# A change to a kernel

A Trainium2 kernel in raw Bass. Each change is traced through the code before it is run; then its result is given, and at the end why.

## The inputs

From the reference program:

~~~python
kernel_name = 'mk_macaron_d1_jaxref_r4_0c7779'
~~~

The reference program's inputs, by name, type and shape:

~~~text
L0_attn_x: float32 [4, 1024, 256]
L0_attn_W_dq: float32 [256, 64]
L0_attn_W_uq: float32 [64, 256]
L0_attn_W_dkv: float32 [256, 64]
L0_attn_W_uk: float32 [64, 256]
L0_attn_W_uv: float32 [64, 256]
L0_attn_W_o: float32 [256, 256]
L0_ffn_gate_weight: float32 [8, 256]
L0_ffn_gate_up_proj: float32 [8, 512, 256]
L0_ffn_down_proj: float32 [8, 256, 256]
L0_ffn_similarity_matrix: float32 [8, 8]
~~~

## The kernel

This version passes the check below. Parts that the changes do not touch are left out, as marked.

~~~python
from contextlib import ExitStack
import concourse.bass as bass
from concourse import mybir
F32 = mybir.dt.float32
F32R = mybir.dt.float32r
BF16 = mybir.dt.bfloat16
F16 = mybir.dt.float16
I32 = mybir.dt.int32
ALU = mybir.AluOpType
ACT = mybir.ActivationFunctionType
AX_X = mybir.AxisListType.X
P = 128
B, S, D = 4, 1024, 256
N = B * S
NT = N // P
DC = D // P
E = 8
EP = P // 4
F = 256
EW = 2 * F + D
# ... lines 21 to 24 left out
H, DK, DL = 16, 16, 64
HG = 4
# ... lines 27 to 33 left out
PARTS = 3
# ... lines 35 to 42 left out
ST_BANKS = 3
AHEAD = 11
READER_LATENCY = 1000
def wait(eng, sem, value):
    if not isinstance(value, int) or value > 0:
        eng.wait_ge(sem, value)
def hold(eng, sem, value, T):
    wait(eng, sem, value)
    if not isinstance(value, int):
        eng.sem_inc(T.holds_passed[eng.engine], 1)
class Chain:
    def __init__(self, eng, sem):
        self.eng, self.sem, self.n = eng, sem, 0
    def link(self, ins):
        self.n += 1
        ins.then_inc(self.sem, 1)
        self.eng.wait_ge(self.sem, self.n)
class Mem:
    def __init__(self, nc, ctx, tag):
        self.nc, self.ctx, self.tag = nc, ctx, tag
    def sb(self, name, shape, dt=F32):
        return self.ctx.enter_context(self.nc.sbuf_tensor(f"{self.tag}_{name}", shape, dt))
    def ps(self, name, shape, dt=F32):
        return self.ctx.enter_context(self.nc.psum_tensor(f"{self.tag}_{name}", shape, dt))
    def sem(self, name):
        return self.ctx.enter_context(self.nc.semaphore(f"{self.tag}_{name}"))
# ... lines 69 to 97 stand in the diff
        ln = LayerNorm(nc, T, M)
        CH = NT // U
        raw, inv = M.sb("raw", [P, 2, U, H, OW]), M.sb("inv", [P, 2, U, H])
        att = M.sb("att", [P, 2, U, H, DK])
        aT = M.sb("aT", [P, U, DC, P])
        xn = M.sb("xn", [P, 2, U, D])
        xT = M.sb("xT", [P, DC, U, P])
        lT = M.sb("lT", [P, P])
        psA, psW, psT, psL = ([M.ps(f"{n}{i}", [P, 512]) for i in range(2)] for n in ("psA", "psW", "psT", "psL"))
        xn_stored = [M.sem(f"xn_stored{b}") for b in range(2)]
        xn_ready, t_done, xT_ready, l_done, l_copied = (M.sem(n) for n in ("xn_ready", "t_done", "xT_ready", "l_done", "l_copied"))
        xn_view = xn_dram.rearrange("(n p) d -> p n d", p=P)
        attended = o_dram is not None
        if attended:
            raw_loaded = [M.sem(f"raw_loaded{b}") for b in range(2)]
            inv_ready, att_ready, at_done, aT_ready, w_done, added = (
                M.sem(n) for n in ("inv_ready", "att_ready", "at_done", "aT_ready", "w_done", "added"))
            o_view = o_dram.rearrange("(n p) w -> p n w", p=P)
        block = ctx.enter_context(nc.Block())
        def row(c, s):
            return x[:, bass.ds(c * U + s, 1), :].rearrange("p a d -> p (a d)")
        def steps(eng, step):
            def has(c):
                return lambda d: not isinstance(c, int) or 0 <= c + d < CH
            for c in range(-2, 2):
                step(c, c % 2, has(c))
            with eng.Fori(1, CH // 2 - 1) as it:
                for b in range(2):
                    step(it * 2 + b, b, has(it))
            for c in range(CH - 2, CH + 2):
                step(c, c % 2, has(c))
        @block.sync
        def _(sp):
            def load(c, b):
                sp.dma_start(raw[:, b].rearrange("p n h w -> p n (h w)"), o_view[:, bass.ds(c * U, U), :]).then_inc(raw_loaded[b], 16)
            def step(c, b, has):
                if attended and has(4):
                    hold(sp, att_ready, c * U + (2 * U + U), T)
                    load(c + 4, b)
                if has(0):
                    hold(sp, xn_ready, c * U + U, T)
# ... lines 139 to 145 stand in the diff
                loads(sp, pair)
            if attended:
                for b in range(2):
                    load(b, b)
            for c in range(-2, 2):
                step(c, c % 2, lambda d: 0 <= c + d < CH)
            with sp.Fori(1, CH // 2 - 2) as it:
                for b in range(2):
# ... lines 154 to 159 stand in the diff
        def _(pool):
            def step(c, b, has):
                if attended and has(2):
                    a = c + 2
                    hold(pool, inv_ready, a + 1, T)
                    hold(pool, at_done, c * U + U, T)
# ... lines 166 to 173 stand in the diff
            def step(c, b, has):
                if attended and has(2):
                    dve.wait_ge(raw_loaded[b], (c // 2) * 16 + 32)
                    wait(dve, att_ready, c * U + U)
                    nc.vector.reciprocal(inv[:, b], raw[:, b, :, :, DK]).then_inc(inv_ready, 1)
                if not has(0):
                    return
                for s in range(U):
                    if attended:
# ... lines 183 to 185 left out
                        if s:
                            hold(dve, added, n, T)
                            ln.tile_stats(s - 1, x[:, bass.ds(n - 1, 1), :])
                    else:
# ... lines 190 to 192 left out
                        ln.tile_stats(s, x[:, bass.ds(c * U + s, 1), :])
                if attended:
                    hold(dve, added, c * U + U, T)
                    ln.tile_stats(U - 1, x[:, bass.ds(c * U + U - 1, 1), :])
# ... lines 197 to 205 left out
        def _(pe):
# ... lines 207 to 209 left out
            def project(c, s):
                n = c * U + s
                pe.wait_ge(aT_ready, n + 1)
                wait(pe, added, n - 1)
# ... lines 214 to 216 left out
            def turn_att(c, b, s):
                n = c * U + s
                pe.wait_ge(att_ready, n + 1)
                wait(pe, aT_ready, n - 1)
# ... lines 221 to 224 left out
            def turn(c, b, s):
                n = c * U + s
                pe.wait_ge(xn_ready, n + 1)
                wait(pe, xT_ready, n - 1)
# ... lines 229 to 231 left out
            def scores(c):
                pe.wait_ge(xT_ready, c * U + U)
                for k in range(DC):
                    for s in range(U):
                        ins = nc.tensor.matmul(psL[0][s * EP:(s + 1) * EP, 0:P], T.gateT[:, k, :], xT[:, k, s, :],
                                               start=(k == 0), stop=(k == DC - 1))
                ins.then_inc(l_done, 1)
            def turn_scores(c):
                pe.wait_ge(l_copied, c * 2 + 1)
                nc.tensor.transpose(psL[1][:, 0:P], lT[:], T.ident[:]).then_inc(l_done, 1)
            def step(c, b, has):
                if has(-2):
                    scores(c - 2)
                for s in range(U):
                    if attended and has(0):
                        project(c, s)
                    if attended and has(1):
                        turn_att(c + 1, 1 - b, s)
                    if has(-1):
                        turn(c - 1, 1 - b, s)
                    if has(-2) and s == 1:
# ... lines 253 to 255 left out
        def _(act):
            def step(c, b, has):
                if has(-2):
                    act.wait_ge(l_done, c * 2 - 3)
                    nc.scalar.copy(lT[:], psL[0][:, 0:P]).then_inc(l_copied, 1)
                for s in range(U):
                    if attended and has(1):
                        n = (c + 1) * U + s
                        act.wait_ge(at_done, n + 1)
                        wait(act, w_done, n + 1 - U)
                        nc.scalar.copy(aT[:, s], psA[s % 2][:, 0:D].rearrange("p (k t) -> p k t", k=DC)).then_inc(aT_ready, 1)
                    if has(-1):
                        n = (c - 1) * U + s
                        act.wait_ge(t_done, n + 1)
                        wait(act, l_done, c * 2 - 3)
                        nc.scalar.copy(xT[:, :, s, :], psT[s % 2][:, 0:D].rearrange("p (k t) -> p k t", k=DC)).then_inc(xT_ready, 1)
                    if has(-2) and s == 1:
                        act.wait_ge(l_done, c * 2 - 2)
                        nc.scalar.copy(logits[:, bass.ds((c - 2) * U, U), :],
# ... lines 275 to 282 stand in the diff
        M = Mem(nc, ctx, tag)
        shape = [P, NT, E]
        top = [M.sb(f"top{k}", [P, NT]) for k in range(TOPK)]
        choice = [M.sb(f"choice{k}", [P, NT]) for k in range(TOPK)]
        picked = M.sb("picked", [P, TOPK, NT, E])
        work = M.sb("work", [P, NT, E])
        rest = M.sb("rest", [P, NT, E])
        gap, expgap, den = (M.sb(n, [P, NT]) for n in ("gap", "expgap", "den"))
        primary, masked, unmasked = (M.sb(n, [P, E]) for n in ("primary", "masked", "unmasked"))
        sim, simw = M.sb("sim", [P, E, E]), M.sb("simw", [P, E, E])
        best, best_j, moved, emap = (M.sb(n, [P, E]) for n in ("best", "best_j", "moved", "emap"))
        target = M.sb("target", [P, SLOTC])
        routed = M.sb("routed", [P, SLOTC, E], BF16)
        big = M.sb("big", [P, SLOTC, E])
        upto = M.sb("upto", [P, SLOTC + 1, E])
        ones = M.sb("ones", [P, SLOTC])
        zeros = M.sb("zeros", [P, MT], F16)
        counts_i, tiles_i = M.sb("counts_i", [P, E], I32), M.sb("tiles_i", [P, E], I32)
        tiles, tiles_end, row0 = (M.sb(n, [P, E]) for n in ("tiles", "tiles_end", "row0"))
        place, place_i = M.sb("place", [P, SLOTC]), M.sb("place_i", [P, SLOTC], I32)
        lane_i, tile_i = M.sb("lane_i", [P, SLOTC], I32), M.sb("tile_i", [P, SLOTC], I32)
        lane, tile = M.sb("lane", [P, SLOTC], F16), M.sb("tile", [P, SLOTC], F16)
        ended = M.sb("ended", [P, MT, E])
        expert_f = M.sb("expert_f", [P, MT])
        CW = 8
        number16 = M.sb("number16", [P, P, CW], F16)
        lane_hot = M.sb("lane_hot", [P, 2, P, CW], F16)
# ... lines 310 to 339 stand in the diff
            v = nc.vector
            c.link(v.memset(ones[:], 1.0))
            c.link(v.memset(zeros[:], 0.0))
            c.link(v.memset(upto[:, 0, :], 0.0))
            src = logits
            for k in range(TOPK):
                c.link(v.tensor_reduce(top[k][:], src[:], AX_X, ALU.max))
                c.link(v.tensor_tensor(work[:], src[:], bc(top[k][:], 2, shape), ALU.not_equal))
                c.link(v.scalar_tensor_tensor(work[:], work[:], float(E), bc(iota_e, 1, shape), ALU.mult, ALU.add))
                c.link(v.tensor_reduce(choice[k][:], work[:], AX_X, ALU.min))
                ins = v.tensor_tensor(picked[:, k], bc(iota_e, 1, shape), bc(choice[k][:], 2, shape), ALU.is_equal)
                ins.then_inc(picked_ready, 1)
                dve.wait_ge(picked_ready, k + 1)
                if k == 0:
                    c.link(v.scalar_tensor_tensor(rest[:], picked[:, 0], -BIG, logits[:], ALU.mult, ALU.add))
                    src = rest
            v.tensor_tensor(gap[:], top[1][:], top[0][:], ALU.subtract).then_inc(gap_ready, 1)
            dve.wait_ge(counted, 1)
            c.link(v.tensor_reduce(primary[:], ps_count[:, 0:NT * E].rearrange("p (n e) -> p e n", e=E), AX_X, ALU.add))
            c.link(v.tensor_scalar(primary[:], primary[:], 1.0, None, ALU.min))
            v.tensor_scalar(unmasked[:], primary[:], -1.0, 1.0, ALU.mult, ALU.add)
            c.link(v.tensor_scalar(masked[:], primary[:], BIG, -BIG, ALU.mult, ALU.add))
            ee = [P, E, E]
            dve.wait_ge(T.w_loaded, T.N_W)
            c.link(v.tensor_tensor(sim[:], T.simb[:], bc(primary[:], 1, ee), ALU.mult))
            c.link(v.tensor_tensor(sim[:], sim[:], bc(masked[:], 1, ee), ALU.add))
            c.link(v.tensor_reduce(best[:], sim[:], AX_X, ALU.max))
            c.link(v.tensor_tensor(simw[:], sim[:], bc(best[:], 2, ee), ALU.not_equal))
            c.link(v.scalar_tensor_tensor(simw[:], simw[:], float(E), bc(iota_e, 1, ee), ALU.mult, ALU.add))
            c.link(v.tensor_reduce(best_j[:], simw[:], AX_X, ALU.min))
            c.link(v.scalar_tensor_tensor(moved[:], best[:], THRESHOLD, unmasked[:], ALU.is_ge, ALU.mult))
            c.link(v.tensor_tensor(best_j[:], best_j[:], iota_e, ALU.subtract))
            c.link(v.tensor_tensor(best_j[:], best_j[:], moved[:], ALU.mult))
            c.link(v.tensor_tensor(emap[:], best_j[:], iota_e, ALU.add))
            full = [P, SLOTC, E]
            c.link(v.tensor_tensor(big[:], picked[:].rearrange("p k n e -> p (k n) e"), bc(emap[:], 1, full), ALU.mult))
            c.link(v.tensor_reduce(target[:], big[:], AX_X, ALU.add))
            v.tensor_tensor(routed[:], bc(iota_e, 1, full), bc(target[:], 2, full), ALU.is_equal).then_inc(routed_ready, 1)
            dve.wait_ge(exp_ready, 1)
# ... lines 379 to 393 left out
            c.link(v.tensor_tensor_scan(tiles_end[:], ones[:, 0:E], tiles[:], 0.0, ALU.mult, ALU.add))
            c.link(v.tensor_tensor(row0[:], tiles_end[:], tiles[:], ALU.subtract))
            c.link(v.tensor_scalar(row0[:], row0[:], float(P), None, ALU.mult))
            c.link(v.tensor_tensor(big[:], upto[:, 0:SLOTC, :], before, ALU.add))
            c.link(v.tensor_tensor(big[:], big[:], bc(row0[:], 1, full), ALU.add))
            c.link(v.tensor_tensor(big[:], big[:], routed[:], ALU.mult))
# ... lines 400 to 405 left out
            def hot(r, b):
                cols = bass.ds(r * CW, CW)
                lanes, tiles_of = [P, P, CW], [P, MT, CW]
                wait(dve, hot_used, r - 1)
                v.tensor_tensor(tile_hot[:, b], number16[:, 0:MT], bc(tile[:, cols], 1, tiles_of),
                                ALU.is_equal).then_inc(hot_ready, 1)
                v.tensor_tensor(lane_hot[:, b], number16[:], bc(lane[:, cols], 1, lanes),
                                ALU.is_equal).then_inc(hot_ready, 1)
            dve.wait_ge(exp_ready, 2)
            table_steps(dve, hot)
            te = [P, MT, E]
            c.link(v.tensor_tensor(ended[:], bc(T.iota[:, 0:MT], 2, te), bc(tiles_end[:], 1, te), ALU.is_ge))
            c.link(v.tensor_reduce(expert_f[:], ended[:], AX_X, ALU.add))
            c.link(v.tensor_scalar(R.expert[:], expert_f[0:1, :], float(E - 1), None, ALU.min))
            dve.wait_ge(table_done, 1)
            found = ps_table[:, 0:MT]
            c.link(v.scalar_tensor_tensor(empty[:], found, 0.0, T.unused_row[:], ALU.is_equal, ALU.mult))
            c.link(v.scalar_tensor_tensor(R.slot[:], found, -1.0, empty[:], ALU.add, ALU.add))
            c.link(v.tensor_scalar(R.token[:], R.slot[:], N - 1, None, ALU.bitwise_and))
        @block.gpsimd
        def _(pool):
            def by_column(r, b):
                cols = bass.ds(r * CW, CW)
                hold(pool, hot_ready, r * 2 + 1, T)
# ... lines 430 to 447 stand in the diff
                pe.wait_ge(hot_ready, r * 2 + 2)
                pe.wait_ge(col_ready, r + 1)
                pe.wait_ge(number_ready, r + 1)
                for j in range(CW):
                    for number in (tile_col, tile_lane):
                        ins = nc.tensor.matmul(ps_table[:, 0:MT], lane_hot[:, b, :, j], number[:, b, :, j], start=False, stop=False)
                ins.then_inc(hot_used, 1)
            table_steps(pe, add)
            nc.tensor.matmul(ps_table[:, 0:MT], lane_hot[:, 1, :, 0], zeros[:], start=False, stop=True).then_inc(table_done, 1)
def phase_experts(nc, T, tag, R, W, xn_dram, y_dram):
    with ExitStack() as ctx:
        M = Mem(nc, ctx, tag)
        UT = 8
        ITS = MT // UT
        RING = 4
        index, target = M.sb("index", [P, UT], I32), M.sb("target", [P, UT], I32)
        xg = M.sb("xg", [P, RING, D])
        xT = [M.sb(f"xT{part}", [P, 2, DC, P], F32R) for part in range(2)]
        hT = [M.sb(f"hT{part}", [P, 2, DC, P], F32R) for part in range(2)]
# ... lines 467 to 469 left out
        psX, psH, psG, psY = ([M.ps(f"{n}{i}", [P, 512]) for i in range(2)] for n in ("psX", "psH", "psG", "psY"))
        x_loaded, y_stored = ([M.sem(f"{n}{i}") for i in range(RING)] for n in ("x_loaded", "y_stored"))
        index_ready, xt_done, xhigh_ready, xlow_ready, gu_done, sg_ready, hid_ready, ht_done, hhigh_ready, hlow_ready, y_done, \
            y_ready = (
                M.sem(n) for n in ("index_ready", "xt_done", "xhigh_ready", "xlow_ready", "gu_done", "sg_ready", "hid_ready",
                                   "ht_done", "hhigh_ready", "hlow_ready", "y_done", "y_ready"))
        block = ctx.enter_context(nc.Block())
        def steps(body, eng):
            body(0)
            with eng.Fori(1, ITS - 1) as it:
                body(it)
            body(ITS - 1)
        def some(t):
            return not isinstance(t, int) or 0 <= t < MT
        def chunks(ps):
            return ps[:, 0:D].rearrange("p (c t) -> p c t", c=DC)
        @block.gpsimd
        def _(pool):
            def indices(it, s):
                t, cols = it * UT + s, slice(s, s + RING)
                first = isinstance(it, int) and it == 0
                hold(pool, xt_done, t + 1 - RING, T)
                nc.gpsimd.tensor_copy(index[:, cols], R.token[:, bass.ds(t, RING)]).then_inc(index_ready, 1)
# ... lines 493 to 495 left out
            def places(it, s):
                for i in range(RING):
                    hold(pool, y_stored[i], (it - 2) * (16 * UT // RING) + 16 * (s // RING) + 16, T)
                nc.gpsimd.tensor_copy(target[:, s:s + RING], R.slot[:, bass.ds(it * UT + s - UT, RING)]).then_inc(index_ready, 1)
            def gather(it, s):
                i = s % RING
                hold(pool, xt_done, it * UT + s + 1 - RING, T)
                nc.gpsimd.indirect_dma_start(xg[:, i, :], None, xn_dram,
                                             bass.IndirectOffsetOnAxis(ap=index[:, s:s + 1], axis=0)).then_inc(x_loaded[i], 16)
# ... lines 505 to 509 left out
            def body(it):
# ... lines 511 to 528 left out
        def _(pe):
            def transpose_x(it, s):
                t = it * UT + s
                pe.wait_ge(x_loaded[s % RING], it * (16 * UT // RING) + 16 * (s // RING) + 16)
                wait(pe, xlow_ready, t - 1)
# ... lines 534 to 536 left out
            def transpose_h(t, s):
                pe.wait_ge(hid_ready, t + 1)
                wait(pe, hlow_ready, t - 1)
# ... lines 540 to 548 left out
            def gate_up(t, s, e):
                pe.wait_ge(xlow_ready, t + 1)
                wait(pe, hid_ready, t - 1)
                product(psG[s % 2][:], xT, s, e, slice(0, 2 * F)).then_inc(gu_done, 1)
            def down(t, s, e):
                pe.wait_ge(hlow_ready, t + 1)
                wait(pe, y_ready, t - 1)
                product(psY[s % 2][:, 0:D], hT, s, e, slice(2 * F, EW)).then_inc(y_done, 1)
            def expert(t):
                return pe.value_load(R.expert[0:1, bass.ds(t, 1)], min_val=0, max_val=E - 1)
            def body(it):
# ... lines 560 to 579 left out
        def _(act):
            def high_x(t, s):
                act.wait_ge(xt_done, t + 1)
                wait(act, gu_done, t - 1)
                nc.scalar.copy(xT[0][:, s % 2], chunks(psX[s % 2])).then_inc(xhigh_ready, 1)
            def high_h(t, s):
                act.wait_ge(ht_done, t + 1)
                wait(act, y_done, t - 1)
                nc.scalar.copy(hT[0][:, s % 2], chunks(psH[s % 2])).then_inc(hhigh_ready, 1)
            def copy_y(it, s):
                t = it * UT + s
                act.wait_ge(y_done, t + 1)
                wait(act, y_stored[s % RING], it * (16 * UT // RING) + 16 * (s // RING))
                nc.scalar.copy(y[:, s % RING, :], psY[s % 2][:, 0:D]).then_inc(y_ready, 1)
            def body(it):
                for s in range(UT):
                    t = it * UT + s
                    act.wait_ge(gu_done, t + 1)
                    wait(act, hid_ready, t - 1)
# ... lines 599 to 612 left out
        def _(dve):
            def low_x(t, s):
                dve.wait_ge(xhigh_ready, t + 1)
                nc.vector.tensor_tensor(xT[1][:, s % 2], chunks(psX[s % 2]), xT[0][:, s % 2], ALU.subtract).then_inc(xlow_ready, 1)
            def low_h(t, s):
                dve.wait_ge(hhigh_ready, t + 1)
                nc.vector.tensor_tensor(hT[1][:, s % 2], chunks(psH[s % 2]), hT[0][:, s % 2], ALU.subtract).then_inc(hlow_ready, 1)
            def body(it):
                for s in range(UT):
                    t = it * UT + s
                    dve.wait_ge(sg_ready, t + 1)
                    wait(dve, ht_done, t - 1)
                    nc.vector.tensor_tensor(hid[:, s % 2, :], sg[:, s % 2, :], psG[s % 2][:, F:2 * F], ALU.mult).then_inc(hid_ready, 1)
# ... lines 626 to 633 left out
def phase_sum(nc, T, tag, R, x, y_dram, out):
    with ExitStack() as ctx:
        M = Mem(nc, ctx, tag)
        yk = M.sb("yk", [P, 2, TOPK, U, D])
        y_loaded = [M.sem(f"y_loaded{b}") for b in range(2)]
        first_added, added, stored = (M.sem(n) for n in ("first_added", "added", "stored"))
# ... lines 640 to 644 left out
        def _(sp):
            def load(c, b):
                for k in range(TOPK):
                    sp.dma_start(yk[:, b, k], y_view[:, k, bass.ds(c * U, U), :]).then_inc(y_loaded[b], 16)
# ... lines 649 to 663 left out
        def _(dve):
            with dve.Fori(0, CH // 2) as it:
                for b in range(2):
                    for s in range(U):
# ... lines 668 to 671 left out
                        nc.vector.scalar_tensor_tensor(row, yk[:, b, 0, s, :], R.weight[:, 0, bass.ds(n, 1)], row,
                                                       ALU.mult, ALU.add).then_inc(first_added, 1)
                    for s in range(U):
# ... lines 675 to 677 left out
                        nc.vector.scalar_tensor_tensor(row, yk[:, b, 1, s, :], R.weight[:, 1, bass.ds(n, 1)], row,
                                                       ALU.mult, ALU.add).then_inc(added, 1)
class LayerNorm:
    def __init__(self, nc, T, M):
        self.nc, self.T = nc, T
        self.stats, self.moments = M.sb("stats", [P, U, 6]), M.sb("moments", [P, U, 2])
        self.std, self.rstd = M.sb("std", [P, U]), M.sb("rstd", [P, U])
        self.stats_done, self.var_ready, self.std_ready = (M.sem(n) for n in ("stats_done", "var_ready", "std_ready"))
# ... lines 686 to 700 left out
class Stacks:
    GB = H // HG
    N_LOADS = len(Q_PARTS) + len(K_PARTS) + 1
    def __init__(self, M, qk_dram, v_dram):
        self.qk_dram, self.v_dram = qk_dram, v_dram
        self.qst = [M.sb(f"qst{s}", [P, HG, S], BF16) for s in range(SLOTS)]
        self.kst = [M.sb(f"kst{s}", [P, HG, S], BF16) for s in range(SLOTS)]
        self.v_rows = [M.sb(f"v_rows{s}", [P, QT, HG * DK]) for s in range(SLOTS)]
        self.loaded = [M.sem(f"loaded{s}") for s in range(SLOTS)]
    def load(self, sp, g, slot):
        b, hg = g // self.GB, g % self.GB
        for kind, st, which in ((0, self.qst, Q_PARTS), (1, self.kst, K_PARTS)):
            for r, part in enumerate(which):
                src = self.qk_dram[kind, part, bass.ds(hg * (HG * DK), HG * DK), bass.ds(b * S, S)]
                sp.dma_start(st[slot][r * DK:(r + 1) * DK, :, :],
                             src.rearrange("(h d) t -> d h t", d=DK)).then_inc(self.loaded[slot], 16)
        src = self.v_dram[bass.ds(b * S, S), bass.ds(hg * (HG * DK), HG * DK)]
        sp.dma_start(self.v_rows[slot][:], src.rearrange("(j p) w -> p j w", p=P)).then_inc(self.loaded[slot], 16)
def phase_qkv(nc, T, tag, R, x, y_dram, A):
    with ExitStack() as ctx:
        M = Mem(nc, ctx, tag)
        ln = LayerNorm(nc, T, M)
        W = U * P
        CH = N // W
        NU = 4
# ... lines 726 to 729 left out
        parts = M.sb("parts", [P, NU, PARTS, W], BF16)
# ... lines 731 to 736 left out
        y_loaded = [M.sem(f"y_loaded{b}") for b in range(2)]
        parts_stored = [M.sem(f"parts_stored{u}") for u in range(NU)]
        first_added, added, xn_ready, t_done, xT_ready, c_done, cT_ready, u_done, high_ready, left_ready, mid_ready, \
            low_ready, v_done, v_ready = (
                M.sem(n) for n in ("first_added", "added", "xn_ready", "t_done", "xT_ready", "c_done", "cT_ready",
                                   "u_done", "high_ready", "left_ready", "mid_ready", "low_ready", "v_done", "v_ready"))
        v_stored = [M.sem(f"v_stored{b}") for b in range(2)]
# ... lines 744 to 758 left out
        def _(sp):
            def load(c, b):
                for k in range(TOPK):
                    sp.dma_start(yk[:, b, k], y_view[:, k, bass.ds(c * U, U), :]).then_inc(y_loaded[b], 16)
            def store(c, b, more):
# ... lines 764 to 766 left out
                for u in range(NU):
                    hold(sp, low_ready, c * NU + u + 1, T)
                    rows = slice((u % 2) * P, (u % 2) * P + P)
                    sp.dma_start(qk_dram[u // 2, :, rows, bass.ds(c * W, W)].rearrange("a p t -> p a t"),
                                 parts[:, u]).then_inc(parts_stored[u], 16)
                hold(sp, v_ready, c * 2 + 2, T)
                sp.dma_start(v_view[:, bass.ds(c * U, U), :], vx[:, b]).then_inc(v_stored[b], 16)
# ... lines 774 to 789 left out
        def _(pool):
            def step(c, b, now, ahead):
                for u in range(NU if now else 0):
                    hold(pool, mid_ready, c * NU + u + 1, T)
                    nc.gpsimd.tensor_tensor(parts[:, u, 2, :], left[:, u % 2, :], parts[:, u, 1, :],
                                            ALU.subtract).then_inc(low_ready, 1)
            steps(pool, step)
        @block.vector
        def _(dve):
            def step(c, b, now, ahead):
# ... lines 800 to 803 left out
                for s in range(U):
                    if now:
                        r = c * NU + s
                        dve.wait_ge(high_ready, r + 1)
                        wait(dve, low_ready, r - 1)
                        nc.vector.tensor_tensor(left[:, s % 2, :], psU[s % 2][:], parts[:, s, 0, :], ALU.subtract).then_inc(left_ready, 1)
                    if ahead:
# ... lines 811 to 813 left out
                        nc.vector.scalar_tensor_tensor(row(a, s), yk[:, b, 0, s, :], weight[0], row(a, s),
                                                       ALU.mult, ALU.add).then_inc(first_added, 1)
# ... lines 816 to 818 left out
                        nc.vector.scalar_tensor_tensor(row(a, s), yk[:, b, 1, s, :], weight[1], row(a, s),
                                                       ALU.mult, ALU.add).then_inc(added, 1)
                if ahead:
                    stats(U - 1)
                if ahead:
                    ln.variance(dve, a)
                    ln.reciprocal(dve, a)
                    for s in range(U):
                        if s == 0:
                            wait(dve, t_done, c + 1)
# ... lines 829 to 831 left out
        def _(pe):
            def turn(c, b):
                pe.wait_ge(xn_ready, c * U + U)
                wait(pe, xT_ready, c * DC)
# ... lines 836 to 839 left out
            def latents(c, b):
                pe.wait_ge(xT_ready, c * DC + DC)
                wait(pe, cT_ready, c)
# ... lines 843 to 845 left out
            def up(c, b, u):
                pe.wait_ge(cT_ready, c + 1)
                wait(pe, left_ready, c * NU + u - 1)
# ... lines 849 to 851 left out
            def values(c, b, i):
                wait(pe, v_ready, c * 2 + i - 1)
# ... lines 854 to 876 left out
        def _(act):
            def copy_turned(c):
                act.wait_ge(t_done, c + 1)
                wait(act, c_done, c)
                for k in range(DC):
                    nc.scalar.copy(xT[:, k, :], psT[k][:]).then_inc(xT_ready, 1)
            def copy_latents(c, b):
                act.wait_ge(c_done, c + 1)
                wait(act, v_done, (c - 1) * 2)
                nc.scalar.copy(cT[:, b], psC[:]).then_inc(cT_ready, 1)
            def high(c, u):
                r = c * NU + u
                act.wait_ge(u_done, r + 1)
                wait(act, parts_stored[u], c * 16)
                nc.scalar.copy(parts[:, u, 0, :], psU[u % 2][:]).then_inc(high_ready, 1)
            def middle(c, u):
                act.wait_ge(left_ready, c * NU + u + 1)
                nc.scalar.copy(parts[:, u, 1, :], left[:, u % 2, :]).then_inc(mid_ready, 1)
            def copy_values(c, b, i):
                act.wait_ge(v_done, c * 2 + i + 1)
                wait(act, v_stored[b], (c // 2) * 16)
                nc.scalar.copy(vx[:, b, 2 * i:2 * i + 2, :], psV[i][:].rearrange("p (s d) -> p s d", s=2)).then_inc(v_ready, 1)
# ... lines 899 to 947 left out
        can = []
# ... lines 949 to 985 left out
def phase_attention(nc, T, tag, A, o_dram):
    with ExitStack() as ctx:
        M = Mem(nc, ctx, tag)
# ... lines 989 to 995 left out
        qst, kst, v_rows, loaded, N_LOADS = A.qst, A.kst, A.v_rows, A.loaded, A.N_LOADS
# ... lines 997 to 1007 left out
        o_stored = [M.sem(f"o_stored{c}") for c in range(2)]
        m_loaded, filled, drained, max_ready, m_ready, st_done, exp_done, pv_done, o_copied, pool_done, chain = (
            M.sem(n) for n in ("m_loaded", "filled", "drained", "max_ready", "m_ready", "st_done", "exp_done", "pv_done",
                               "o_copied", "pool_done", "chain"))
        RING0 = NS + 1 + AHEAD
        RING = NS + 3
# ... lines 1014 to 1040 left out
        def _(sp):
            def store_out(g):
                b, hg = g // A.GB, g % A.GB
                for c in range(2):
                    hold(sp, drained, out_at(g, c), T)
# ... lines 1046 to 1082 left out
        def _(pe):
            def score(u, slot, r, bank):
                h, i, k0, w, _ = units[u]
                wait(pe, drained, r + 1 - RING_BANKS)
                nc.tensor.matmul(psR[bank][:, 0:w], qst[slot][0:KROWS, h, i * P:(i + 1) * P],
                                 kst[slot][0:KROWS, h, k0:k0 + w], start=True, stop=True).then_inc(filled, 1)
            def turn_max(g, r, bank):
                wait(pe, drained, r + 1 - RING_BANKS)
                pe.wait_ge(max_ready, g + 1)
                nc.tensor.transpose(psR[bank][0:MROW, 0:P], maxq[:].rearrange("p h i -> p (h i)"), T.ident[:]).then_inc(filled, 1)
            def turn_out(g, c, r, bank):
                wait(pe, drained, r + 1 - RING_BANKS)
# ... lines 1095 to 1098 left out
            def score_t(g, k, j, c, h):
                n, a = n_st[j, c, h], max(c * 512, j * P)
                ps = psS[n % ST_BANKS][:, a - c * 512:512]
                wait(pe, exp_done, g * ST + n + 1 - ST_BANKS)
# ... lines 1103 to 1107 left out
            def pv(g, k, j, c):
# ... lines 1109 to 1112 left out
                if j == 0:
                    wait(pe, o_copied, g * 2 + c - 1)
# ... lines 1115 to 1119 left out
            def step(g, k, later, with_before):
                base, idx, asked = ring_base(g), 0, False
                pe.wait_ge(m_loaded, g * (16 * PARTS) + 16 * PARTS)
                for what, *at in plan_step(units, later, with_before)[0]:
# ... lines 1124 to 1130 left out
                    if what == "s":
                        u, ahead = at
                        if ahead == 2 and not asked:
                            pe.wait_ge(loaded[(k + 2) % SLOTS],
# ... lines 1135 to 1142 left out
            pe.wait_ge(loaded[0], 16 * N_LOADS)
# ... lines 1144 to 1146 left out
            pe.wait_ge(loaded[1], 16 * N_LOADS)
# ... lines 1148 to 1154 left out
        def _(act):
            def copy_out(g, c):
                act.wait_ge(pv_done, g * PV + n_pv[QHALF * (c + 1) - 1, c] + 1)
                nc.scalar.copy(oT[:, c, :], psO[c][:]).then_inc(o_copied, 1)
            def step(g, k, later, with_before):
                for (j, c), n in n_pv.items():
                    if j > 1:
                        act.wait_ge(pv_done, g * PV + n_pv[j - 2, c] + 1)
                    else:
                        wait(act, pv_done, (g - 1) * PV + n_pv[j + QHALF * (c + 1) - 2, c] + 1)
# ... lines 1165 to 1174 left out
        def _(dve):
            def link(ins, g, n):
                ins.then_inc(chain, 1)
                dve.wait_ge(chain, g * CHAIN + n)
# ... lines 1179 to 1193 left out
            def split_max(g, r, bank):
                dve.wait_ge(filled, r + 1)
                wait(dve, m_loaded, g * (16 * PARTS))
                nc.vector.tensor_scalar(neg[:], psR[bank][0:MROW, 0:P], -1.0, None, ALU.mult).then_inc(drained, 1)
                dve.wait_ge(drained, r + 1)
                link(nc.vector.tensor_copy(mparts[:, 0], neg[:]), g, 2)
                link(nc.vector.tensor_tensor(mid[:], neg[:], mparts[:, 0], ALU.subtract), g, 3)
                link(nc.vector.tensor_copy(mparts[:, 1], mid[:]), g, 4)
                nc.vector.tensor_tensor(mparts[:, 2], mid[:], mparts[:, 1], ALU.subtract).then_inc(m_ready, 1)
            def copy_rows(g, c, r, bank):
                dve.wait_ge(filled, r + 1)
                wait(dve, o_stored[c], g * 16)
                nc.vector.tensor_copy(orow[:, c], psR[bank][:].rearrange("p (x w) -> p x w", w=VW)[:, :, 0:OW]).then_inc(drained, 1)
            def step(g, k, later, with_before):
                base = ring_base(g)
                for idx, (what, at, *_) in enumerate(plan_step(units, later, with_before)[1]):
# ... lines 1210 to 1221 left out
            for u in range(AHEAD):
                row_max(u, NS + 1 + u, (NS + 1 + u) % RING_BANKS)
            steps(step)(dve)
            for c in range(2):
                copy_rows(NG - 1, c, out_at(NG - 1, c) - 1, ring_bank(NG - 1, 2 + c))
class Tables:
# ... lines 1228 to 1233 stand in the diff
    row_i, lane_i = M.sb("row_i", [P, MT], I32), M.sb("lane_i", [P, 1], I32)
    T.iota, T.eps = M.sb("iota", [P, P]), M.sb("eps", [P, 1])
    T.col_number, T.lane_number = M.sb("col_number", [P, SLOTC]), M.sb("lane_number", [P, 1])
    T.unused_row = M.sb("unused_row", [P, MT])
    made = M.sem("made")
    T.const_ready = M.sem("const_ready")
    T.N_CONST = 1
    with nc.Block() as block:
        @block.gpsimd
        def _(pool):
            g = nc.gpsimd
            c = Chain(pool, made)
            c.link(g.memset(T.ones_f[:], 1.0))
            c.link(g.memset(T.ones_bf[:], 1.0))
            c.link(g.memset(T.gateT[:], 0.0))
            c.link(g.memset(T.causal[:], 0.0))
            c.link(g.memset(T.causal_t[:], 0.0))
# ... lines 1251 to 1256 stand in the diff
                                   pattern=square, channel_multiplier=-1))
            c.link(g.affine_select(out=T.causal[:, 512 - P:], in_=T.causal[:, 512 - P:], compare_op=ALU.is_ge, fill=NEG, base=0,
                                   pattern=[[-1, P]], channel_multiplier=1))
            c.link(g.affine_select(out=T.causal_t[:], in_=T.causal_t[:], compare_op=ALU.is_ge, fill=NEG, base=0,
                                   pattern=square, channel_multiplier=-1))
            c.link(g.iota(iota_i[:], [[1, P]], base=0, channel_multiplier=0))
            c.link(g.iota(col_i[:], [[P, SLOTC]], base=0, channel_multiplier=0))
            c.link(g.iota(lane_i[:], [[0, 1]], base=1, channel_multiplier=1))
            c.link(g.iota(row_i[:], [[P, MT]], base=TOPK * N + 1, channel_multiplier=1))
            c.link(g.memset(T.eps[:], EPS))
            c.link(g.tensor_copy(T.iota[:], iota_i[:]))
# ... lines 1268 to 1270 left out
class Routing:
    def __init__(self, M, k):
        self.weight = M.sb(f"weight{k}", [P, TOPK, NT])
        self.token = M.sb(f"token{k}", [P, MT], I32)
        self.slot = M.sb(f"slot{k}", [P, MT], I32)
        self.expert = M.sb(f"expert{k}", [1, MT], I32)
def program(nc, x, W_dq, W_uq, W_dkv, W_uk, W_uv, W_o, gate, gate_up, down, similarity, out):
    with ExitStack() as ctx:
        M = Mem(nc, ctx, "all")
        T = Tables()
        xs = M.sb("x", [P, NT, D])
        logits = M.sb("logits", [P, NT, E])
        R = Routing(M, 0)
        T.gateT, T.simb = M.sb("gateT", [P, DC, EP]), M.sb("simb", [P, E, E])
        T.wdown = M.sb("wdown", [P, DC, 2 * DL])
        T.wup, T.wuv = M.sb("wup", [P, D]), M.sb("wuv", [P, D])
        T.wo = M.sb("wo", [P, DC, D])
        T.w_loaded, T.gate_loaded = M.sem("w_loaded"), M.sem("gate_loaded")
        T.x_loaded = [M.sem(f"x_loaded{i}") for i in range(3)]
        T.holds_passed = {e.engine: M.sem(n) for e, n in ((nc.gpsimd, "pool_holds"), (nc.sync, "sp_holds"), (nc.vector, "dve_holds"))}
        xn_dram = nc.dram_tensor("xn_rows", (N, D), F32).ap()
        y_dram = nc.dram_tensor("y_rows", (TOPK * N + MT * P, D), F32).ap()
        qk_dram = nc.dram_tensor("qk_parts", (2, PARTS, D, N), BF16).ap()
        v_dram = nc.dram_tensor("v_rows", (N, D), F32).ap()
        o_dram = nc.dram_tensor("o_rows", (N, H * OW), F32).ap()
        phase_constants(nc, T, M)
        x_view = x.rearrange("(n p) d -> p n d", p=P)
# ... lines 1298 to 1301 left out
        T.N_W = 16 * len(weights)
        assert E == NT // U and D == F and U * EP == P
        def load_x(sp, pair):
            if isinstance(pair, int) and pair == 0:
                sp.dma_start(T.gateT[:, :, 0:E], split(gate)).then_inc(T.gate_loaded, 16)
                for c in range(2):
                    n = slice(c * U, (c + 1) * U)
                    sp.dma_start(xs[:, n, :], x_view[:, n, :]).then_inc(T.x_loaded[c], 16)
                return
            hold(sp, T.x_loaded[2], (pair - 1) * 16, T)
            n = bass.ds(pair * (2 * U), 2 * U)
            sp.dma_start(xs[:, n, :], x_view[:, n, :]).then_inc(T.x_loaded[2], 16)
        def load_others(sp):
            for dst, src in weights:
                sp.dma_start(dst, src).then_inc(T.w_loaded, 16)
        def moe(tag, o_rows, *loads):
            with ExitStack() as layer:
                W = Weights(nc, T, Mem(nc, layer, tag), gate_up, down)
                phase_logits(nc, T, tag + "l", xs, xn_dram, logits, W, o_rows, *loads)
                phase_route(nc, T, tag + "r", logits, R, W)
                phase_experts(nc, T, tag + "e", R, W, xn_dram, y_dram)
        moe("a", None, load_x, load_others)
        with ExitStack() as both:
            A = Stacks(Mem(nc, both, "stacks"), qk_dram, v_dram)
            phase_qkv(nc, T, "q", R, xs, y_dram, A)
            phase_attention(nc, T, "t", A, o_dram)
        moe("b", o_dram)
        phase_sum(nc, T, "s", R, xs, y_dram, out)
def kernel(L0_attn_x, L0_attn_W_dq, L0_attn_W_uq, L0_attn_W_dkv, L0_attn_W_uk, L0_attn_W_uv, L0_attn_W_o, L0_ffn_gate_weight,
# ... lines 1331 to 1335 left out
    arrays = {
# ... lines 1337 to 1340 left out
        "gate_up": rows(np.transpose(L0_ffn_gate_up_proj, (0, 2, 1))),
        "down": rows(np.transpose(L0_ffn_down_proj, (0, 2, 1))),
        "similarity": rows(L0_ffn_similarity_matrix).reshape(E * E),
# ... lines 1344 to 1350 left out
~~~

## The check

Each version is built for the chip and then run in the instruction-level simulator with its race detector on. The run must end, and the outputs must be finite and agree with the reference within bounds. A version can fail by a data race, a semaphore race, a deadlock, NaN or inf, wrong values, a read of memory that it has not written, or a refusal by the build. The simulator fills memory that was never written with NaN and refuses most reads of bytes that still belong to an earlier tile.

## Change 1, to the kernel above

~~~diff
--- before.py
+++ after.py
@@ -69,29 +69,31 @@
 def bc(ap, axis, shape):
     return ap.unsqueeze(axis).to_broadcast(shape)
 class Weights:
-    ROUTED = 2
+    CHUNKS = [(k, cols) for k in range(DC) for cols in (slice(0, 512), slice(512, EW))]
     def __init__(self, nc, T, M, gate_up, down):
         self.nc, self.T = nc, T
         self.sources = ((slice(0, 2 * F), gate_up), (slice(2 * F, EW), down))
         self.parts = [M.sb(f"w{part}", [P, DC, E, EW], F32R) for part in range(2)]
         self.loaded = [M.sem(f"w_loaded{b}") for b in range(2)]
-        self.high_ready, self.low_ready = M.sem("w_high"), M.sem("w_low")
-    def whole(self, e):
-        return self.parts[1][:, :, bass.ds(e, 1), :].bitcast(F32)
-    def load(self, sp, e, b):
-        hold(sp, self.loaded[b], (e // 2) * 32, self.T)
+        self.high_ready, self.low_done, self.low_ready = M.sem("w_high"), M.sem("w_low_done"), M.sem("w_low")
+    def load(self, sp, e):
         for cols, src in self.sources:
-            sp.dma_start(self.parts[1][:, :, bass.ds(e, 1), cols].bitcast(F32).rearrange("p c a f -> p (c a) f"),
-                         src[bass.ds(e, 1), :, :].rearrange("a (c p) f -> p (a c) f", p=P)).then_inc(self.loaded[b], 16)
-    def high(self, act, e, b):
-        act.wait_ge(self.loaded[b], (e // 2) * 32 + 32)
-        self.nc.scalar.copy(self.parts[0][:, :, bass.ds(e, 1), :], self.whole(e)).then_inc(self.high_ready, 1)
-    def low(self, pool, e):
-        hold(pool, self.high_ready, e + 1, self.T)
-        one = bass.ds(e, 1)
-        for k in range(DC):
-            self.nc.gpsimd.tensor_tensor(self.parts[1][:, k, one, :], self.parts[1][:, k, one, :].bitcast(F32),
-                                         self.parts[0][:, k, one, :], ALU.subtract).then_inc(self.low_ready, 1)
+            sp.dma_start(self.parts[1][:, :, e, cols].bitcast(F32),
+                         src[e].rearrange("(c p) f -> p c f", p=P)).then_inc(self.loaded[e % 2], 16)
+    def high(self, act, e):
+        act.wait_ge(self.loaded[e % 2], (e // 2) * 32 + 32)
+        self.nc.scalar.copy(self.parts[0][:, :, e, :], self.parts[1][:, :, e, :].bitcast(F32)).then_inc(self.high_ready, 1)
+    def difference(self, pe, e, banks):
+        pe.wait_ge(self.high_ready, e + 1)
+        for n, (k, cols) in enumerate(self.CHUNKS):
+            out = banks[n][:, 0:cols.stop - cols.start]
+            wait(pe, self.low_ready, (e - 1) * len(self.CHUNKS) + n + 1)
+            self.nc.tensor.matmul(out, self.T.ident[:], self.parts[1][:, k, e, cols].bitcast(F32), start=True, stop=False)
+            self.nc.tensor.matmul(out, self.T.minus[:], self.parts[0][:, k, e, cols], start=False, stop=True).then_inc(self.low_done, 1)
+    def low(self, act, e, banks):
+        for n, (k, cols) in enumerate(self.CHUNKS):
+            act.wait_ge(self.low_done, (e + 1) * len(self.CHUNKS))
+            self.nc.scalar.copy(self.parts[1][:, k, e, cols], banks[n][:, 0:cols.stop - cols.start]).then_inc(self.low_ready, 1)
 def phase_logits(nc, T, tag, x, xn_dram, logits, W, o_dram=None, loads=None, load_others=None):
     with ExitStack() as ctx:
         M = Mem(nc, ctx, tag)
@@ -139,7 +141,6 @@
                     sp.dma_start(xn_view[:, bass.ds(c * U, U), :], xn[:, b]).then_inc(xn_stored[b], 16)
                     if loads and b == 0 and has(4):
                         loads(sp, c // 2 + 2)
-                    W.load(sp, c, b)
                     if loads and isinstance(c, int) and c == CH - 2:
                         load_others(sp)
             for pair in range(2 if loads else 0):
@@ -154,6 +155,8 @@
                     step(it * 2 + b, b, lambda d: True)
             for c in range(CH - 4, CH):
                 step(c, c % 2, lambda d: 0 <= c + d < CH)
+            for e in range(E):
+                W.load(sp, e)
             for b in range(2):
                 sp.wait_ge(xn_stored[b], 16 * (CH // 2))
         @block.gpsimd
@@ -166,8 +169,6 @@
                     for s in range(U):
                         nc.gpsimd.tensor_tensor(att[:, b, s], raw[:, b, s, :, 0:DK], bc(inv[:, b, s, :], 2, [P, H, DK]),
                                                 ALU.mult).then_inc(att_ready, 1)
-                if has(-2) and has(W.ROUTED - 2):
-                    W.low(pool, c - 2)
             steps(pool, step)
         @block.vector
         def _(dve):
@@ -275,8 +276,6 @@
                                        psL[1][:, 0:P].rearrange("p (s e) -> p s e", s=U)[:, :, 0:E]).then_inc(l_copied, 1)
                 if has(0):
                     ln.deviation(act, c)
-                if has(-2) and has(W.ROUTED - 2):
-                    W.high(act, c - 2, b)
             steps(act, step)
 def phase_route(nc, T, tag, logits, R, W):
     with ExitStack() as ctx:
@@ -310,30 +309,37 @@
         tile_hot, tile_col, tile_lane = (M.sb(n, [P, 2, MT, CW], F16) for n in ("tile_hot", "tile_col", "tile_lane"))
         empty = M.sb("empty", [P, MT])
         ps_count, ps_before, ps_total, ps_table = (M.ps(n, [P, 512]) for n in ("ps_count", "ps_before", "ps_total", "ps_table"))
+        ps_w = [M.ps(f"ps_w{n}", [P, 512]) for n in range(len(W.CHUNKS))]
         chain_sem, gap_ready, exp_ready, picked_ready, counted, routed_ready, ranked, hot_ready, col_ready, \
             number_ready, hot_used, table_done = (
                 M.sem(n) for n in ("chain", "gap_ready", "exp_ready", "picked_ready", "counted", "routed_ready", "ranked",
                                    "hot_ready", "col_ready", "number_ready", "hot_used", "table_done"))
         block = ctx.enter_context(nc.Block())
         iota_e = T.iota[:, 0:E]
-        def table_steps(eng, body):
+        def table_steps(eng, body, between=None):
             for b in range(2):
                 body(b, b)
+            if between:
+                between()
             with eng.Fori(1, SLOTC // CW // 2) as it:
                 for b in range(2):
                     body(it * 2 + b, b)
         @block.scalar
         def _(act):
-            for e in range(E - W.ROUTED, E):
-                W.high(act, e, e % 2)
-            act.wait_ge(gap_ready, 1)
-            nc.scalar.activation(expgap[:], gap[:], ACT.Exp).then_inc(exp_ready, 1)
-            nc.scalar.copy(number16[:], bc(T.iota[:], 2, [P, P, CW])).then_inc(exp_ready, 1)
+            for e in range(E):
+                W.high(act, e)
+                if e:
+                    W.low(act, e - 1, ps_w)
+                if e == 3:
+                    act.wait_ge(gap_ready, 1)
+                    nc.scalar.activation(expgap[:], gap[:], ACT.Exp).then_inc(exp_ready, 1)
+                if e == 5:
+                    nc.scalar.copy(number16[:], bc(T.iota[:], 2, [P, P, CW])).then_inc(exp_ready, 1)
             def by_lane(r, b):
                 act.wait_ge(hot_ready, r * 2 + 1)
                 wait(act, hot_used, r - 1)
                 nc.scalar.activation(tile_lane[:, b], tile_hot[:, b], ACT.Copy, scale=T.lane_number[:]).then_inc(number_ready, 1)
-            table_steps(act, by_lane)
+            table_steps(act, by_lane, lambda: W.low(act, E - 1, ps_w))
         @block.vector
         def _(dve):
             c = Chain(dve, chain_sem)
@@ -430,18 +436,22 @@
                 hold(pool, hot_used, r - 1, T)
                 nc.gpsimd.tensor_tensor(tile_col[:, b], tile_hot[:, b], bc(T.col_number[:, cols], 1, [P, MT, CW]),
                                         ALU.mult).then_inc(col_ready, 1)
-            for e in range(E - W.ROUTED, E):
-                W.low(pool, e)
             table_steps(pool, by_column)
         @block.tensor
         def _(pe):
+            for e in range(2):
+                W.difference(pe, e, ps_w)
             pe.wait_ge(picked_ready, 1)
             nc.tensor.matmul(ps_count[:, 0:NT * E], T.ones_f[:], picked[:, 0].rearrange("p n e -> p (n e)"),
                              start=True, stop=True).then_inc(counted, 1)
+            for e in range(2, 5):
+                W.difference(pe, e, ps_w)
             pe.wait_ge(routed_ready, 1)
             rhs = routed[:].rearrange("p c e -> p (c e)")
             nc.tensor.matmul(ps_before[:], T.lower_bf[:], rhs, start=True, stop=True)
             nc.tensor.matmul(ps_total[:], T.ones_bf[:], rhs, start=True, stop=True).then_inc(ranked, 1)
+            for e in range(5, E):
+                W.difference(pe, e, ps_w)
             pe.wait_ge(hot_ready, 2)
             nc.tensor.matmul(ps_table[:, 0:MT], lane_hot[:, 0, :, 0], zeros[:], start=True, stop=False)
             def add(r, b):
@@ -1228,6 +1238,7 @@
     pass
 def phase_constants(nc, T, M):
     T.ident, T.ident_bf = M.sb("ident", [P, P]), M.sb("ident_bf", [P, P], BF16)
+    T.minus = M.sb("minus", [P, P], F32R)
     T.causal, T.causal_t = M.sb("causal", [P, 512]), M.sb("causal_t", [P, P], BF16)
     T.lower_bf, T.ones_bf, T.ones_f = M.sb("lower_bf", [P, P], BF16), M.sb("ones_bf", [P, P], BF16), M.sb("ones_f", [P, P])
     iota_i, col_i = M.sb("iota_i", [P, P], I32), M.sb("col_i", [P, SLOTC], I32)
@@ -1251,6 +1262,7 @@
             square = [[1, P]]
             c.link(g.affine_select(out=T.ident[:], in_=T.ones_f[:], compare_op=ALU.is_equal, fill=0.0, base=0,
                                    pattern=square, channel_multiplier=-1))
+            c.link(g.tensor_scalar(T.minus[:], T.ident[:], -1.0, None, ALU.mult))
             c.link(g.affine_select(out=T.ident_bf[:], in_=T.ones_bf[:], compare_op=ALU.is_equal, fill=0.0, base=0,
                                    pattern=square, channel_multiplier=-1))
             c.link(g.affine_select(out=T.lower_bf[:], in_=T.ones_bf[:], compare_op=ALU.is_gt, fill=0.0, base=0,
~~~

### Trace

1. The hunks, in order.
- `Weights`: `ROUTED` and `whole` go; `CHUNKS` and `low_done` arrive. `load` loses its `hold`, `high` takes a static `e`, `difference` (PE) is new, and `low` moves from Pool to ACT. Touched: `parts[0]`, `parts[1]`, `loaded[0..1]`, `high_ready`, `low_done`, `low_ready`.
- `phase_logits`, sync: `W.load(sp, c, b)` leaves the step; eight `W.load(sp, e)` follow the last step.
- `phase_logits`, Pool and ACT: `W.low` and `W.high` leave the steps.
- `phase_route`, declarations: four PSUM tensors `ps_w`; `table_steps` gets `between`.
- `phase_route`, ACT: `high` and `low` interleaved with the exp and the `number16` copy; the last `low` runs between table steps.
- `phase_route`, Pool and PE: `low` is gone from Pool; PE gets `difference` at three places.
- `phase_constants`: `T.minus`, `[P, P]` F32R, written by a Pool `tensor_scalar`.

2. `CHUNKS`. DC = 256/128 = 2 and EW = 768, so the list has (0, 0:512), (0, 512:768), (1, 0:512), (1, 512:768): four entries. Every output is at most 512 fp32, one bank, which is the limit the Trainium skill gives for a matmul (PSUM page). The names in the comprehension are module globals, so the class body evaluates.

3. PSUM room. `phase_route` had `ps_count`, `ps_before`, `ps_total` and `ps_table`, four `[P, 512]` banks; `ps_w` adds four. That makes eight, exactly the PSUM. `phase_logits` holds its eight in its own `ExitStack`, closed before `phase_route` starts. It fits.

4. Does `difference` read finished operands? `T.minus` is linked after `T.ident` by `c.link(g.tensor_scalar(T.minus[:], T.ident[:], ...))`, in the chain that ends before the constants block does. It is produced as F32R, and the matmul pairs it with `parts[0]`, also F32R, written by `high`. The other matmul pairs `T.ident` (F32) with `parts[1]` bitcast to F32, the type the DMA wrote. `start=True` is on the first of the two, and each chunk owns a bank, so no other group clears its bits. The value left is w minus high. It is legal and has the intended meaning.

5. Can `low` overwrite `parts[1]` too early? For e=0, `act.wait_ge(self.low_done, 4)` requires all four closing matmuls of e=0; for e=7, 32. PE matmuls complete in program order by the TensorE page, so the ident matmuls have read by then. `high(e)` read the same bytes before it raised `high_ready`, which `difference` awaits. Closed.

6. Can `difference` overwrite a bank before `low` has copied it? `wait(pe, self.low_ready, (e - 1) * 4 + n + 1)`: e=0 gives -3 to 0, no wait; e=1, n=0 gives 1, the first copy of e=0; e=4, n=2 gives 15, the third copy of e=3; e=7, n=3 gives 28, the last of e=6. Each names the copy out of that very bank. Closed.

7. Is there a cycle? ACT does high0, high1, low0, high2, low1, high3, low2, exp, high4, low3, high5, low4, `number16`, high6, low5, high7, low6, by_lane 0 and 1, low7. PE does diff 0 and 1, count, diff 2 to 4, the rank matmuls, diff 5 to 7, the table.
- diff1 needs high1 and low0; low0 needs only diff0.
- The count needs `picked_ready` 1, which DVE raises without ACT. low2 needs diff2, after the count; the exp follows, and `gap_ready` is raised before DVE waits `counted`.
- PE waits `routed_ready` after diff4; DVE raises it before `dve.wait_ge(exp_ready, 1)`. low4 needs diff4, already issued, so `number16` raises `exp_ready` to 2 without the rank matmuls.
- low6 needs diff6 and diff7 needs low6, copied before the table steps. by_lane 0 and 1 need `hot_ready` 1 and 3; `hot(0)` and `hot(1)` wait for no `hot_used`. low7 needs diff7, which precedes PE's `hot_ready` wait.
No cycle is found among these.

8. The removed hold. The old `load` began `hold(sp, self.loaded[b], (e // 2) * 32, self.T)`: load 2 waited for 32, load 4 for 64, load 6 for 96. So on each of the two semaphores only one expert's pair of DMAs was in flight. The new `load` waits for nothing, and `for e in range(E): W.load(sp, e)` issues sixteen DMAs in a row. `loaded[0]` receives 8 × 16 = 128 from e = 0, 2, 4, 6, all possibly in flight; `loaded[1]` likewise from the odd experts.

9. What the waiter assumes. `act.wait_ge(self.loaded[e % 2], (e // 2) * 32 + 32)` asks 32 for e=0, 64 for e=2, 96 for e=4, 128 for e=6. The 32 is meant to be the two DMAs of e=0. Could issue order on one queue save it? The Trainium skill (DMA page) says completion is not FIFO per issuing engine, and that with two DMAs in flight on one semaphore a wait can pass because a later DMA's increments fill the count; it asks for one semaphore per in-flight slot. Expert 2's 32 increments, or a mixture, can satisfy expert 0's wait. Only the last wait on each semaphore, at 128, is a full total.

10. Does something else order the loads before `high(0)`? After them sync only waits `xn_stored[b]`, which the row stores raise, not these loads. A block boundary between the phases stops engines; nothing printed makes it await DMAs, and the explicit `xn_stored` waits suggest that it does not. Were the loads drained there, the waits would be harmless; no printed line does that. No printed hold between the loads, and no printed wait before `high(0)`, replaces the removed one.

11. Comparison with neighbours that share semaphores: `load_others` puts all weights on `T.w_loaded`, but its reader waits the total `T.N_W`; `load_x` puts pairs on `x_loaded[2]` but keeps `hold(sp, T.x_loaded[2], (pair - 1) * 16, T)`. A partial count with several DMAs in flight is new in this diff.

12. Remaining places. The DMA views `parts[1][:, :, e, cols]` and `src[e].rearrange("(c p) f -> p c f")` agree as [128, 2, cols]. `T.minus` adds 512 bytes per partition. Pool loses its weight work and keeps `by_column`; its waits there are unchanged. Whether `phase_experts` waits on `low_ready` is in omitted lines; if it does at the old total of 16, the new total of 32 cannot hang it.

13. Weighing. Values, PSUM banks, operand types and the engine cycle close. What stays open is `loaded[0..1]`: partial waits met by increments of unordered DMAs, present in the first `moe` call. If it bites, `high(0)` also reads bytes still arriving, but the ambiguous wait is the root and is met first. The forecast is a semaphore race at the first `high` waits.

Verdict before the run: it fails with a semaphore race (chance of passing: 9 in 100).

### Result

The version failed with a semaphore race.

~~~text
SemaphoreRace: Activation (I-796) waits for semaphore $110 a_w_loaded0 >= 32, which can be met by SP (I-148) (incremented it to 16), SP (I-149) (incremented it to 32) and also by SP (I-160) (incremented it to 112), SP (I-161) (incremented it to 128): on hardware the wait may pass after either.
~~~

## Trying a fix

Steps 8 and 9 found this: Activation's I-796 is the wait of `high(0)` for 32 on `a_w_loaded0`; SP's I-148 and I-149 are expert 0's loads, I-160 and I-161 expert 6's. One semaphore per expert separates them, keeping the unheld loads that the change wanted.

~~~diff
--- before.py
+++ after.py
@@ -75,12 +75,12 @@
         self.sources = ((slice(0, 2 * F), gate_up), (slice(2 * F, EW), down))
         self.parts = [M.sb(f"w{part}", [P, DC, E, EW], F32R) for part in range(2)]
-        self.loaded = [M.sem(f"w_loaded{b}") for b in range(2)]
+        self.loaded = [M.sem(f"w_loaded{e}") for e in range(E)]
         self.high_ready, self.low_done, self.low_ready = M.sem("w_high"), M.sem("w_low_done"), M.sem("w_low")
     def load(self, sp, e):
         for cols, src in self.sources:
             sp.dma_start(self.parts[1][:, :, e, cols].bitcast(F32),
-                         src[e].rearrange("(c p) f -> p c f", p=P)).then_inc(self.loaded[e % 2], 16)
+                         src[e].rearrange("(c p) f -> p c f", p=P)).then_inc(self.loaded[e], 16)
     def high(self, act, e):
-        act.wait_ge(self.loaded[e % 2], (e // 2) * 32 + 32)
+        act.wait_ge(self.loaded[e], 32)
         self.nc.scalar.copy(self.parts[0][:, :, e, :], self.parts[1][:, :, e, :].bitcast(F32)).then_inc(self.high_ready, 1)
     def difference(self, pe, e, banks):
~~~

Each semaphore now receives exactly two increments of 16 in a layer, and its only wait asks for the full 32, so no other expert's load can meet it. The cost is six more semaphores per layer, which could meet the limit on semaphores, though the printed phases hold only some dozens. The race stopped the run at the first `high`, so the PE differences and any left-out wait on `low_ready` remain untested; the traced counts favour a pass. Chance of passing: 82 in 100.

The patched version stopped with an error in the simulator.

~~~text
RuntimeError: Attempt to update semaphore #130 be_xlow_ready but uncleared and last updated by al_l_copied
~~~

### A second try, on top of the first

The first fault is gone, but its patch took too many semaphores. `be_xlow_ready` was given number 130, which `al_l_copied` had raised and nothing cleared. `al_l_copied` is the last semaphore of layer a's first phase, so the first one freed there; likely the unused numbers had run out and freed ones were handed out. The passing kernel took four per layer in `Weights`: `loaded` twice, `high_ready`, `low_ready`. The try takes eleven: `loaded` eight times, `low_done` and the other two. Even two `loaded` would make five, so a repair has to return to four without making partial waits ambiguous. One `loaded` semaphore, awaited at its full total of 16 × 2 × 8 = 256, does both and keeps the loads unheld. One semaphore with a hold before every load would also count four, but would serialize the loads.

~~~diff
--- before.py
+++ after.py
@@ -75,12 +75,12 @@
         self.sources = ((slice(0, 2 * F), gate_up), (slice(2 * F, EW), down))
         self.parts = [M.sb(f"w{part}", [P, DC, E, EW], F32R) for part in range(2)]
-        self.loaded = [M.sem(f"w_loaded{e}") for e in range(E)]
+        self.loaded = M.sem("w_loaded")
         self.high_ready, self.low_done, self.low_ready = M.sem("w_high"), M.sem("w_low_done"), M.sem("w_low")
     def load(self, sp, e):
         for cols, src in self.sources:
             sp.dma_start(self.parts[1][:, :, e, cols].bitcast(F32),
-                         src[e].rearrange("(c p) f -> p c f", p=P)).then_inc(self.loaded[e], 16)
+                         src[e].rearrange("(c p) f -> p c f", p=P)).then_inc(self.loaded, 16)
     def high(self, act, e):
-        act.wait_ge(self.loaded[e], 32)
+        act.wait_ge(self.loaded, E * 32)
         self.nc.scalar.copy(self.parts[0][:, :, e, :], self.parts[1][:, :, e, :].bitcast(F32)).then_inc(self.high_ready, 1)
     def difference(self, pe, e, banks):
~~~

All sixteen loads are issued without a wait on ACT, so waiting for 256 cannot deadlock, and no subset of their increments reaches it. `Weights` again takes four semaphores, so the program's total equals that of the version that passed. The last run reached layer b's experts, so the PE differences and both logits phases had already run there without a race. Left open are the final sum and the numerical agreement of the weight parts. Chance of passing: 90 in 100.

The patched version passed the check.

The run confirms that the wait for all 256 ends the race and that four semaphores per layer fit; the patched version was not run on a chip. It adds more order than needed: `high(0)` awaits all eight experts' loads and loses its overlap with the later ones. The second try's "a repair has to return to four" is too strong: semaphores could be saved elsewhere, as by counting `table_done` on `counted`. The first try's "only some dozens" fits one phase at a time, but freed numbers that nothing cleared count too: in the kernel that passed first, the printed lines of all phases together take about 150. The second try's list of what was left open also lacked most of layer b's expert phase, since the run before it stopped at an update of `be_xlow_ready`.

## Why change 1 failed

The DMA page of the Trainium skill decides the race: completion is not FIFO per issuing engine, and in-flight DMAs sharing a semaphore can fill each other's count. Before the change, the `hold` in `load` kept one expert's pair in flight per semaphore. That page reports stale reads on trn2, so on a chip `high` may copy bytes that have not landed (not run).

The second fault is one of supply. The skill gives a NeuronCore 256 semaphores, and by the first try's message the simulator refuses to let a freed one that nothing cleared be raised as a new one. The kernel that passed took four per layer for `Weights`. The change makes that five with `low_done`, and the first try eleven. The run with four passes, which bears out the count, though the exact number that fits is not printed.

The trace in hindsight. The forecast was right, and for the right cause. Steps 8 and 9 decided it. The message also settles step 10's doubt, since no block boundary made the wait safe. The trace counts PSUM banks in step 3 but nowhere counts semaphores, although step 1 lists the new `low_done`. The first try's run shows that this supply is tight. Whether five per layer would also have failed was not run. The patched version's pass bears out steps 4 to 7 on the banks, the operands and the engine cycle.

To carry over. When a change removes the wait that throttled DMAs sharing a semaphore, recheck every reader: a wait for less than the total then in flight can be met by later DMAs. Keep the later DMAs ordered after the wait or, as the removed `hold` did, after the increments it counts, give each in-flight group its own semaphore, or share one and wait for its full total, and count the semaphores of the whole program before adding any.
